# A change to a kernel

A Trainium2 kernel in raw Bass. Each change is traced through the code before it is run; then its result is given, and at the end why.

## The inputs

From the reference program:

~~~python
kernel_name = 'mk_recurrent_d1_jaxref_r4_e008f3'
_drawn_inputs = setup_inputs
def setup_inputs(seed: int=0):
    np.random.seed(seed)
    _w = jnp.asarray
    def _L0_attn_setup():
        import jax, jax.numpy as jnp
        import numpy as np
        D_MODEL = 256
        N_STATE = 256
        def _ssm_scan(A, B_x):
            a = jnp.broadcast_to(A, B_x.shape)
            def combine(c1, c2):
                a1, b1 = c1
                a2, b2 = c2
                return (a1 * a2, a2 * b1 + b2)
            _, h = jax.lax.associative_scan(combine, (a, B_x), axis=1)
            return h
        key = jax.random.key(seed)
        k_x, k_A, k_Bw, k_Bb, k_Cw, k_Cb = jax.random.split(key, 6)
        x = jax.random.normal(k_x, (8, 512, D_MODEL), dtype=jnp.float32)
        log_A = jax.random.normal(k_A, (N_STATE,), dtype=jnp.float32) * 0.1 - 1.0
        bnd_B = 1.0 / np.sqrt(D_MODEL)
        B_w = jax.random.uniform(k_Bw, (N_STATE, D_MODEL), minval=-bnd_B, maxval=bnd_B, dtype=jnp.float32)
        B_b = jax.random.uniform(k_Bb, (N_STATE,), minval=-bnd_B, maxval=bnd_B, dtype=jnp.float32)
        bnd_C = 1.0 / np.sqrt(N_STATE)
        C_w = jax.random.uniform(k_Cw, (D_MODEL, N_STATE), minval=-bnd_C, maxval=bnd_C, dtype=jnp.float32)
        C_b = jax.random.uniform(k_Cb, (D_MODEL,), minval=-bnd_C, maxval=bnd_C, dtype=jnp.float32)
        return {'x': x, 'log_A': log_A, 'B_w': B_w, 'B_b': B_b, 'C_w': C_w, 'C_b': C_b}
    _L0_attn_in = _L0_attn_setup()
    def _L0_ffn_setup():
        import jax, jax.numpy as jnp
        import numpy as np
        B, S, H, I, E, TOP_K = (1, 512, 256, 512, 8, 2)
        key = jax.random.key(seed)
        ks = jax.random.split(key, 6)
        x = jax.random.normal(ks[0], (B, S, H), dtype=jnp.float32)
        Wr = jax.random.normal(ks[1], (H, E), dtype=jnp.float32) * (1.0 / np.sqrt(H))
        br = jnp.zeros((E,), dtype=jnp.float32)
        W1 = jax.random.normal(ks[2], (E, H, I), dtype=jnp.float32) * (1.0 / np.sqrt(H))
        W3 = jax.random.normal(ks[3], (E, H, I), dtype=jnp.float32) * (1.0 / np.sqrt(H))
        W2 = jax.random.normal(ks[4], (E, I, H), dtype=jnp.float32) * (1.0 / np.sqrt(I))
        return {'x': x, 'Wr': Wr, 'br': br, 'W1': W1, 'W3': W3, 'W2': W2}
    _L0_ffn_in = _L0_ffn_setup()
    _d = {'L0_attn_x': _L0_attn_in['x'], 'L0_attn_log_A': _L0_attn_in['log_A'], 'L0_attn_B_w': _L0_attn_in['B_w'], 'L0_attn_B_b': _L0_attn_in['B_b'], 'L0_attn_C_w': _L0_attn_in['C_w'], 'L0_attn_C_b': _L0_attn_in['C_b'], 'L0_ffn_Wr': _L0_ffn_in['Wr'], 'L0_ffn_br': _L0_ffn_in['br'], 'L0_ffn_W1': _L0_ffn_in['W1'], 'L0_ffn_W3': _L0_ffn_in['W3'], 'L0_ffn_W2': _L0_ffn_in['W2']}
    _x0 = _d['L0_attn_x']
    _d['L0_attn_x'] = jax.random.normal(jax.random.fold_in(jax.random.key(seed), 1), (8, 1024, 256), dtype=_x0.dtype)
    del _x0
    return _d
def setup_inputs(seed=0):
    import zlib
    import numpy as np
    out = dict(_drawn_inputs(seed))
    spreads = {'L0_ffn_br': (0.0, 0.293)}
    factors = {'L0_attn_log_A': 64.0, 'L0_attn_B_b': 8.0, 'L0_attn_C_b': 6.491}
    for name, (base, spread) in spreads.items():
        noise = np.random.default_rng([zlib.crc32(name.encode()), seed]).standard_normal(out[name].shape)
        drawn = base * np.exp(spread * noise) if base else spread * noise
        out[name] = jnp.asarray(drawn.astype(out[name].dtype))
    for name, factor in factors.items():
        out[name] = (out[name] * factor).astype(out[name].dtype)
    return out
~~~

## The kernel

This version passes the check below. Parts that the changes do not touch are left out, as marked.

~~~python
from contextlib import ExitStack, contextmanager
import concourse.bass as bass
from concourse import mybir
P = 128
BATCH, SEQ, D = 8, 1024, 256
E, I = 8, 512
N_STATE = 256
EPS = 1e-5
T = BATCH * SEQ
TILES = T // P
CT = 4
CHUNKS = TILES // CT
CW = CT * P
KD = D // P
ROW = D + 2
KI = I // P
KN = N_STATE // P
TW = 2 * P
PAIR_TILES = 2 * T // TW
# ... lines 20 to 26 left out
W_COLS = 2 * KD * I + KI * D
W3_AT, W2_AT = KD * I, 2 * KD * I
W_PARTS = ((0, KD * I), (W3_AT, KD * I), (W2_AT, KI * D))
LO_AT = W2_AT
# ... lines 31 to 53 left out
def loop(eng, start, end, step):
    with eng.Fori(0, (end - start) // step) as n:
        yield n * step + start
def build(nc, x, log_A, B_w, B_b, C_w, C_b, Wr, br, W1, W3, W2, out):
    f32, f32r, bf16, i32 = mybir.dt.float32, mybir.dt.float32r, mybir.dt.bfloat16, mybir.dt.int32
    ALU, ACT, AX = mybir.AluOpType, mybir.ActivationFunctionType, mybir.AxisListType
    x_v = x.rearrange("b (j p) d -> p (b j) d", p=P)
    out_v = out.rearrange("b (j p) d -> p (b j) d", p=P)
    xn_rows = nc.dram_tensor("xn_rows", [T + TW, ROW], f32).ap()
    xn_v = xn_rows[0:T, 0:D].rearrange("(j p) d -> p j d", p=P)
    weights_v = xn_rows[0:T, D:ROW].rearrange("(j p) k -> p j k", p=P)
    y_rows = nc.dram_tensor("y_rows", [T + TW, D], f32).ap()
    y_v = y_rows[0:T, :].rearrange("(j p) d -> p j d", p=P)
    ctx = ExitStack()
    with ctx:
        def sb(name, shape, dt, where=ctx):
            return where.enter_context(nc.sbuf_tensor(name, shape, dt))
        def sem(name):
            return ctx.enter_context(nc.semaphore(name))
        x_kept = sb("x_kept", [P, LOADED_AGAIN[0] * CT, D], f32)
        h_sb = sb("h_sb", [P, BATCH * KN * SEQ], f32)
        ident = sb("ident", [P, P], f32)
        token_idx = sb("token_idx", [P, SLOT_TILES], i32)
        choice_of = sb("choice_of", [P, SLOT_TILES], f32)
        plan = sb("plan", [P, PLAN], i32)
        token_at = sb("token_at", [P, SLOT_TILES], i32)
        weights = sb("weights", [P, TILES, 2], f32)
        A_sb = sb("A_sb", [P, KN], f32)
        Bb_sb = sb("Bb_sb", [P, KN], f32)
        late_x = ExitStack()
        x_late = sb("x_late", [P, len(LOADED_AGAIN) * CT, D], f32, late_x)
        with ExitStack() as head:
            xnT = sb("xnT", [P, CHUNKS, KD, CW], f32, head)
            scratch = sb("scratch", [P, 2 * CT * D], f32, head)
            BwT = sb("BwT", [P, KD, N_STATE], f32, head)
            Wr_sb = sb("Wr_sb", [P, KD, E], f32, head)
            Wr_q = sb("Wr_q", [P, KD, Q], f32, head)
            stats = sb("stats", [P, 4, CT, 6], f32, head)
            meanvar = sb("meanvar", [P, CHUNKS, CT, 2], f32, head)
            rstd = sb("rstd", [P, CHUNKS, CT], f32, head)
            shift = sb("shift", [P, CHUNKS, CT], f32, head)
            br_sb = sb("br_sb", [P, E], f32, head)
            eps_sb = sb("eps_sb", [P, 1], f32, head)
            zero_bf = sb("zero_bf", [P, 2 * SLOT_TILES], bf16, head)
        with ExitStack() as mid:
# ... lines 99 to 109 stand in the diff
            ident_r = sb("ident_r", [P, P], f32r, mid)
        with ExitStack() as tail:
            pick = sb("pick", [P, P], f32r, tail)
            Cb_rows = sb("Cb_rows", [P, 2 * D], f32r, tail)
            Cb_raw = sb("Cb_raw", [P, D], f32, tail)
            Cw_raw = sb("Cw_raw", [P, KD, N_STATE], f32, tail)
            CwT = sb("CwT", [P, KN * D], f32, tail)
            pad_to_weights = sb("pad_to_weights", [P, W_COLS - 2 * KN * D - 3 * D - P], f32, tail)
            yy = sb("yy", [P, CHUNKS, CT * D], f32, tail)
        late_x.close()
        with ExitStack() as odd:
            odd_raw = sb("odd_raw", [P, W_COLS], f32, odd)
            odd_W = sb("odd_W", [P, 2 * W_COLS], f32r, odd)
            odd_xh = sb("odd_xh", [P, KD * P], f32r, odd)
            odd_xl = sb("odd_xl", [P, KD * P], f32r, odd)
            odd_h = sb("odd_h", [P, I], f32, odd)
            odd_hh = sb("odd_hh", [P, I], f32r, odd)
            odd_hl = sb("odd_hl", [P, I], f32r, odd)
            odd_y = sb("odd_y", [P, D], f32, odd)
            odd_y_low = sb("odd_y_low", [P, D], f32, odd)
            odd_xg = sb("odd_xg", [P, ROW], f32, odd)
        with ExitStack() as planning:
            odd_weights = sb("odd_weights", [P, 3 * W_COLS], f32, planning)
            plan_work = sb("plan_work", [P, 2 * KD * P + 3 * I], f32, planning)
        del pad_to_weights, odd_weights
        def x_of(c):
# ... lines 136 to 142 stand in the diff
            plan_cursor[0] += cols
            assert plan_cursor[0] <= plan_work.shape[1]
            return plan_work[:, at:at + cols]
        def xn_of(c):
            home = c - SECOND_USE + FIRST_USE if c >= SECOND_USE else c
            return h_sb[:, home * CT * D:(home + 1) * CT * D].rearrange("p (t d) -> p t d", t=CT)
        def wait_home(eng, c):
            if c == SECOND_USE:
                eng.wait_ge(xn_stored[FIRST_USE // 2], 32)
                eng.wait_ge(xnT_psum, FIRST_USE + CHUNKS - SECOND_USE)
        def wait_xn(eng, c):
            eng.wait_ge(xn_dve_ready, DVE_DONE[c])
            eng.wait_ge(xn_pool_ready, POOL_DONE[c])
            eng.wait_ge(xn_act_ready, ACT_DONE[c])
        zeros = xnT[:, 2, 0, 0:ROW]
        tab = [scratch[:, n * 512:(n + 1) * 512] for n in range(4)]
        cursor = [(BATCH - 1) * KN * SEQ]
        def late(cols, dt=f32):
            at = cursor[0]
            cursor[0] += cols
            assert cursor[0] <= BATCH * KN * SEQ
            v = h_sb[:, at:at + cols]
            return v if dt == f32 else v.bitcast(dt)
        Bw_raw = xnT[:, CHUNKS - 1, 0, :].rearrange("p (k d) -> p k d", k=KN)
        root, newton = xnT[:, CHUNKS - 1, 1, 0:TILES], xnT[:, CHUNKS - 1, 1, TILES:3 * TILES]
        before = late(P)
        ones = late(P)
        before_bf, ones_bf = late(P // 2, bf16), late(P // 2, bf16)
        iota_two = late(SLOT_TILES, bf16)
        iota_f = late(SLOT_TILES)
        token_val, edge_step = late(1), late(1)
        rank_desc = late(E)
        ENDS = PAIRS + 4
        slot_ends = tab[3][:, 2 * SLOT_TILES:2 * SLOT_TILES + ENDS]
        slot_ends_lo, slot_ends_hi = late(ENDS // 2, bf16), late(ENDS // 2, bf16)
        slot, edge = slot_ends[:, 0:PAIRS], slot_ends[:, PAIRS:ENDS]
        slot_lo, edge_lo = slot_ends_lo[:, 0:PAIRS], slot_ends_lo[:, PAIRS:ENDS]
        slot_hi, edge_hi = slot_ends_hi[:, 0:PAIRS], slot_ends_hi[:, PAIRS:ENDS]
        m1, m2 = late(TILES), late(TILES)
        key = tab[3][:, 512 - TILES:512]
        chosen = tab[3][:, 0:TILES * E // 2].bitcast(bf16)
        ends, starts, base = late(E), late(E), late(E)
        total_i = late(E, i32)
        logitsT = late(2 * CW)
        def one_hot_places(flat, tiles, cols):
            return flat[:, 0:tiles * 2 * cols].rearrange("p (n c k) -> p n c k", n=tiles, k=2)
# ... lines 189 to 209 left out
        bank = [ctx.enter_context(nc.psum_tensor(f"bank{n}", [P, 512], f32)) for n in range(8)]
# ... lines 211 to 213 left out
        ps_gate, ps_up, ps_xT, ps_y = (bank[0], bank[1]), (bank[2], bank[3]), bank[4], (bank[5], bank[7])
# ... lines 215 to 224 left out
        xn_dve_ready, xn_pool_ready, xn_act_ready = sem("xn_dve_ready"), sem("xn_pool_ready"), sem("xn_act_ready")
# ... lines 226 to 234 left out
        onehot_ready, onehot_used, table_psum, tables_ready = sem("onehot_ready"), sem("onehot_used"), sem("table_psum"), sem("tables_ready")
# ... lines 236 to 243 left out
        ident_r_ready = sem("ident_r_ready")
# ... lines 245 to 248 left out
        xT_psum, xh_ready, xl_ready = sem("xT_psum"), sem("xh_ready"), sem("xl_ready")
        gate_psum, up_psum, silu_ready, h_ready = sem("gate_psum"), sem("up_psum"), sem("silu_ready"), sem("h_ready")
        hh_ready, hl_ready = sem("hh_ready"), sem("hl_ready")
# ... lines 252 to 266 left out
        def w_part(n, low, of=W_sb):
            at, cols = W_PARTS[n]
            if n == 2:
                return of[:, 2 * at:2 * (at + cols)].rearrange("p (k s d) -> p k s d", k=KI, s=2)[:, :, low, :]
            return of[:, low * LO_AT + at:low * LO_AT + at + cols]
        def raw_part(n, of=raw):
            at, cols = W_PARTS[n]
            return of[:, at:at + cols].rearrange("p (k d) -> p k d", k=KI) if n == 2 else of[:, at:at + cols]
        W_v = (W1.rearrange("e (k p) i -> p e k i", p=P), W3.rearrange("e (k p) i -> p e k i", p=P),
               W2.rearrange("e (k p) d -> p e k d", p=P))
        def load_w(eng, n, e, to=raw):
            at, cols = W_PARTS[n]
            k = W_v[n].shape[2]
            source = W_v[n][:, e, :, :] if isinstance(e, int) else W_v[n][:, bass.ds(e, 1), :, :].rearrange("p e k i -> p (e k) i")
            return eng.dma_start(to[:, at:at + cols].rearrange("p (k i) -> p k i", k=k), source)
# ... lines 282 to 285 left out
        def _(eng):
# ... lines 287 to 297 left out
            def zero_rows():
# ... lines 299 to 302 left out
                for rows in (xn_rows, y_rows):
                    cols = rows.shape[1]
                    eng.dma_start(rows[T:T + TW, :].rearrange("(t p) d -> p t d", p=P),
                                  zeros[:, 0:cols].unsqueeze(1).broadcast_to([P, 2, cols])).then_inc(rows_zeroed, 16)
# ... lines 307 to 323 left out
            for n, (at, cols, b) in enumerate(LAST_PARTS):
                t, j = slice(at // D, (at + cols) // D), (CHUNKS - 1) * CT + at // D
                eng.wait_ge(out_ready, 2 * CHUNKS - 1 + n)
                eng.dma_start(out_v[:, j:j + cols // D, :], x_of(CHUNKS - 1)[:, t, :]).then_inc(out_stored, 16)
            eng.wait_ge(out_stored, 16 * (CHUNKS - 1 + len(LAST_PARTS)))
        @block.gpsimd
        def _(eng):
# ... lines 331 to 357 left out
            for c in range(CHUNKS):
                wait_apart(eng, rstd_ready, LN_GROUP[c] + 1)
                wait_home(eng, c)
                for t in POOL_TILES[c]:
                    last = eng.tensor_scalar(xn_of(c)[:, t, :], x_of(c)[:, t, :], meanvar[:, c, t, 0:1], rstd[:, c, t:t + 1],
                                             ALU.subtract, ALU.mult)
# ... lines 364 to 372 left out
            eng.tensor_tensor(w2, w2, w1, ALU.subtract).then_inc(weights_ready, 1)
            eng.wait_ge(pairs_ready, 1)
            def count(out, numbers, limits):
                n = numbers.shape[1]
                each = compared[:, 0:n * E].rearrange("p (n e) -> p n e", e=E)
                link(eng.tensor_tensor(each, numbers.unsqueeze(2).broadcast_to([P, n, E]),
                                       limits.unsqueeze(1).broadcast_to([P, n, E]), ALU.subtract))
# ... lines 380 to 395 left out
            def switches_of(a, b):
                now, just_now = switches[:, a + 1:b + 1], switches[:, a:b]
                switched = plan_f[:, SWITCH_AT + a:SWITCH_AT + b]
                link(eng.tensor_tensor(switched, now, just_now, ALU.subtract))
# ... lines 400 to 404 left out
            link(eng.tensor_tensor(pair_starts, pair_ends, pairs, ALU.subtract))
# ... lines 406 to 431 left out
            eng.tensor_tensor(token_step, token_step, trash, ALU.subtract).then_inc(token_step_ready, 1)
# ... lines 433 to 446 left out
            def odd_experts():
                link(eng.tensor_tensor(odds_before, odd_ends, odd_of, ALU.subtract))
# ... lines 449 to 456 left out
                link(eng.tensor_tensor(same, place.unsqueeze(2).broadcast_to([P, E, E]), place_of.unsqueeze(1).broadcast_to([P, E, E]), ALU.subtract))
# ... lines 458 to 489 left out
            def add_rows(rows, y):
                return eng.indirect_dma_start(out=y_rows, out_offset=rows, in_=y, in_offset=None, bounds_check=T + TW - 1, oob_is_err=True,
# ... lines 492 to 534 left out
        def _(eng):
# ... lines 536 to 540 left out
            def keep_xnT(c):
                eng.wait_ge(xnT_psum, c + 1)
                for k in range(KD):
                    last = eng.activation(xnT[:, c, k, :], bank[c % 2 * 2 + k][:, :], ACT.Copy)
                last.then_inc(xnT_ready, 1)
            def keep_logits(g):
# ... lines 547 to 549 left out
                eng.activation(logitsT[:, g % 2 * CW:(g % 2 + 1) * CW], ps_logitsT[:, :], ACT.Copy).then_inc(logitsT_ready, 1)
# ... lines 551 to 569 left out
            eng.activation(BwT[:, :, :], bank[5][:, :].rearrange("p (k n) -> p k n", k=KD), ACT.Copy).then_inc(BwT_ready, 1)
            eng.wait_ge(small_loaded, 64)
            eng.activation(Wr_q[:, :, 0:E], Wr_sb[:, :, :], ACT.Copy).then_inc(Wr_ready, 1)
# ... lines 573 to 597 left out
            keep_logits(CHUNKS // 4 - 1)
            for m in range(KN):
                keep_bx(BX_EARLY - 1, m)
            for pos in range(BX_EARLY, BX_BEFORE):
                if pos == BX_EARLY + 1:
                    eng.wait_ge(top2_ready, 2)
                    eng.activation(weights[:, :, 1], m2, ACT.Exp).then_inc(ratio_ready, 1)
                if pos == BX_EARLY + 2:
                    eng.activation(A_sb[:, :], A_sb[:, :], ACT.Sigmoid).then_inc(A_ready, 1)
                    eng.activation(shift[:, 0, 0:1], eps_sb[:, :], ACT.Silu)
                    eng.wait_ge(weights_ready, 1)
                    eng.dma_start(weights_v, weights[:, :, :], allow_slow_non_contiguous=True).then_inc(w_stored, 16)
                for m in range(KN):
                    keep_bx(pos, m)
            for pos in range(BX_BEFORE, BX_AFTER):
                for m in range(KN):
                    keep_bx(pos, m)
            def high(n):
                eng.activation(w_part(n, 0), raw_part(n), ACT.Copy).then_inc(w_high[n], 1)
            def switch_at(i):
                if isinstance(i, int) and i == XG_RING:
                    eng.wait_ge(plan_ready, 6)
                return planned(eng, SWITCH_AT + i, E - 1)
            def load_next(n, switch):
                e = planned(eng, PAIR_EXPERT_AT + switch, E - 1)
                wait_apart(eng, w_low[n], switch)
                load_w(eng, n, e).then_inc(raw_loaded[n], 16)
            def high_if(switch, n):
                with eng.If(switch > 0):
                    eng.wait_ge(raw_loaded[n], switch * 16 + 16)
                    high(n)
                    for m in ((), (0, 1), (2,))[n]:
                        load_next(m, switch + 1)
            eng.wait_ge(xn_dve_ready, DVE_DONE[CHUNKS - 1])
            eng.wait_ge(xn_pool_ready, POOL_DONE[CHUNKS - 1])
            eng.activation(ident_r[:, :], ident[:, :], ACT.Copy).then_inc(ident_r_ready, 1)
            eng.wait_ge(table_psum, 1)
            for n in range(3):
                eng.wait_ge(raw_loaded[n], 16)
                high(n)
            eng.wait_ge(tables_ready, 1)
            eng.wait_ge(choice_ready, 1)
            eng.wait_ge(plan_ready, 4)
            for pos in range(BX_AFTER, CHUNKS - 1):
                for m in range(KN):
                    keep_bx(pos, m)
# ... lines 644 to 650 stand in the diff
                eng.wait_ge(gate_psum, 2 * i + (n + 1))
                eng.activation(hbuf[:, n * 512:(n + 1) * 512], ps_gate[n][:, :], ACT.Silu).then_inc(silu_ready, 1)
            def h_high(i, r, n):
                eng.wait_ge(h_ready, 2 * i + (n + 1))
                eng.activation(hh[:, r, n * 512:(n + 1) * 512], hbuf[:, n * 512:(n + 1) * 512], ACT.Copy).then_inc(hh_ready, 1)
            def keep_y_low(i):
                eng.wait_ge(slot_weighed, i + 1)
                for t in range(2):
                    eng.activation(y_low[:, t, :], ps_y[t][:, D:2 * D], ACT.Identity, scale=w_slot[:, bass.ds(2 * i + t, 1)]).then_inc(y_low_ready, 1)
            def keep_C():
                eng.wait_ge(c_loaded, 48)
                eng.wait_ge(rows_cleared, 1)
                eng.activation(Cb_rows[CB_ROWS[1]:CB_ROWS[1] + 1, 0:D], Cb_raw[CB_ROWS[1]:CB_ROWS[1] + 1, :], ACT.Copy).then_inc(Cb_hi_ready, 1)
                for n in range(2):
                    eng.activation(Cb_rows[0:1, n * D:(n + 1) * D], Cb_raw[0:1, :], ACT.Copy).then_inc(Cb_ready, 1)
                eng.wait_ge(CwT_psum, 1)
                eng.activation(CwT[:, :], bank[6][:, :], ACT.Copy).then_inc(CwT_ready, 1)
            def odd_load(j):
                wait_apart(eng, odd_plan_ready, 1)
                if not isinstance(j, int) or j:
                    wait_apart(eng, odd_w_low, 3 * j)
                e = planned(eng, ODD_EXPERT_AT + j, E - 1)
                for n in range(3):
                    load_w(eng, n, e, odd_raw).then_inc(odd_raw_loaded, 16)
            def odd_high(j, n):
                eng.wait_ge(odd_raw_loaded, 48 * j + 48)
                eng.activation(w_part(n, 0, odd_W), raw_part(n, odd_raw), ACT.Copy).then_inc(odd_w_high, 1)
            def odd_piece(n, j):
                if n == 4:
                    eng.wait_ge(odd_xT_psum, j + 1)
                    eng.activation(odd_xh[:, :], ps_odd[:, 0:KD * P], ACT.Copy).then_inc(odd_xh_ready, 1)
                elif n in (5, 6):
                    eng.wait_ge(odd_up_psum, 2 * j + (n - 4))
                    eng.activation(odd_h[:, (n - 5) * D:(n - 4) * D], ps_odd[:, 0:D], ACT.Silu).then_inc(odd_silu_ready, 1)
                elif n == 7:
                    eng.wait_ge(odd_hT_psum, j + 1)
                    eng.activation(odd_hh[:, :], ps_odd[:, :], ACT.Copy).then_inc(odd_hh_ready, 1)
            def odd_keep_y_low(j):
                eng.wait_ge(odd_weighed, j + 1)
                eng.wait_ge(odd_done, j + 1)
                eng.activation(odd_y_low[:, :], ps_odd[:, D:2 * D], ACT.Identity, scale=w_slot[:, 2 * PAIR_TILES:2 * PAIR_TILES + 1]).then_inc(odd_y_low_ready, 1)
            def expert_step(i, n, y=True, gate=True, xT=True, odd=None, odd_ended=None):
                r = n % 2
                if y:
                    switch = switch_at(i)
                if xT:
                    switch_next = switch_at(i + 2)
                if y:
                    eng.wait_ge(tile_done, i)
                    keep_y_low(i - 1)
                    high_if(switch, 2)
                if odd_ended is not None:
                    odd_keep_y_low(odd_ended)
# ... lines 704 to 722 left out
            x_high(0, first_xh)
# ... lines 724 to 763 left out
        def _(eng):
# ... lines 765 to 804 left out
            def scale_one():
                while scaled[0] < can_scale[0] and not DVE_TILES[scaled[0]]:
                    scaled[0] += 1
                if scaled[0] < can_scale[0]:
                    c = scaled[0]
                    wait_home(eng, c)
                    for t in DVE_TILES[c]:
                        last = eng.tensor_scalar(xn_of(c)[:, t, :], x_of(c)[:, t, :], meanvar[:, c, t, 0:1], rstd[:, c, t:t + 1],
                                                 ALU.subtract, ALU.mult)
# ... lines 814 to 837 left out
            def top2(a, b):
# ... lines 839 to 849 left out
                eng.tensor_tensor(m2[:, at], m2[:, at], m1[:, at], ALU.subtract).then_inc(top2_ready, 1)
# ... lines 851 to 864 left out
            link(eng.tensor_tensor(T3, T0, counts, ALU.subtract))
# ... lines 866 to 870 left out
            link(eng.tensor_tensor(starts, ends, halves_of, ALU.subtract))
# ... lines 872 to 891 left out
            def one_hots(out, index, tiles, cols):
                iota = iota_two[:, 0:2 * cols].rearrange("p (c k) -> p c k", k=2).unsqueeze(1).broadcast_to([P, tiles, cols, 2])
                two = index.rearrange("p (n k) -> p n k", k=2).unsqueeze(2).broadcast_to([P, tiles, cols, 2])
# ... lines 895 to 899 left out
                def compare_hi():
                    one_hots(R_ring[r], slot_hi[:, at], BATCH_TILES, SLOT_TILES)
                link(one_hots(L_ring[r], slot_lo[:, at], BATCH_TILES, P), compare_hi)
                flat = L_ring[r].rearrange("p n c k -> p (n c k)")
                eng.tensor_scalar(flat, flat, token_val, None, ALU.mult).then_inc(onehot_ready, 1)
            def edge_tiles():
                one_hots(edge_R, edge_hi, 2, SLOT_TILES)
            link(one_hots(edge_L, edge_lo, 2, P), edge_tiles)
            last_edges = edge_L[:, 1, :, 1]
            eng.tensor_scalar(last_edges, last_edges, edge_step, None, ALU.mult).then_inc(edges_ready, 1)
            batch(0)
            eng.wait_ge(hist_psum, 1)
            eng.tensor_copy(hist, ps_hist[:, 0:SLOT_TILES]).then_inc(hist_ready, 1)
            batch(1)
            batch(2)
            eng.wait_ge(cum_psum, 1)
            link(eng.tensor_tensor_scan(t0, ones[:, 0:1].broadcast_to([P, SLOT_TILES]), ps_cum[:, SLOT_TILES:2 * SLOT_TILES], 0.0, ALU.mult, ALU.add))
            link(eng.tensor_tensor(t0, t0, ps_cum[:, SLOT_TILES:2 * SLOT_TILES], ALU.subtract))
            eng.tensor_tensor(cum, t0, ps_cum[:, 0:SLOT_TILES], ALU.add).then_inc(cum_ready, 1)
            for b in range(3, BATCHES):
                batch(b)
            eng.wait_ge(token_step_ready, 1)
            eng.wait_ge(table_psum, 1)
            first, second = ps_val[:, 0:SLOT_TILES], ps_val[:, SLOT_TILES:2 * SLOT_TILES]
            link(eng.tensor_copy(val, first))
            link(eng.tensor_tensor(val, val, second, ALU.add))
            link(eng.scalar_tensor_tensor(out=t0, in0=val, scalar=1.0, in1=token_step, op0=ALU.is_ge, op1=ALU.mult))
            link(eng.tensor_tensor(val, val, trash, ALU.add))
            eng.tensor_tensor(token_idx[:, :], t0, val, ALU.add).then_inc(tables_ready, 1)
            eng.tensor_scalar(choice_of[:, :], second, 1.0, None, ALU.is_ge).then_inc(choice_ready, 1)
            def low(n):
                eng.tensor_tensor(w_part(n, 1), raw_part(n), w_part(n, 0).bitcast(f32), ALU.subtract).then_inc(w_low[n], 1)
            def switch_at(i):
                if isinstance(i, int) and i == XG_RING:
                    eng.wait_ge(plan_ready, 6)
                return planned(eng, SWITCH_AT + i, E - 1)
            def low_if(switch, n):
                with eng.If(switch > 0):
                    eng.wait_ge(w_high[n], switch + 1)
                    low(n)
            def weigh(at, rows, column):
                return eng.scalar_tensor_tensor(out=w_slot[:, at], in0=rows[:, D + 1:D + 2], scalar=choice_of[:, bass.ds(column, 1)],
                                                in1=rows[:, D:D + 1], op0=ALU.mult, op1=ALU.add)
            def x_low(i, q, high=xh, low=xl):
                if isinstance(i, int) and i == XG_RING:
# ... lines 945 to 951 stand in the diff
            odd_slot = slice(2 * PAIR_TILES, 2 * PAIR_TILES + 1)
            def odd_low(j, n):
                eng.wait_ge(odd_w_high, 3 * j + (n + 1))
                eng.tensor_tensor(w_part(n, 1, odd_W), raw_part(n, odd_raw), w_part(n, 0, odd_W).bitcast(f32), ALU.subtract).then_inc(odd_w_low, 1)
            def odd_piece(n, j):
                if n == 4:
                    if isinstance(j, int):
                        eng.wait_ge(odd_plan_ready, 2)
                    column = planned(eng, COLUMN_AT + PAIR_TILES + j, SLOT_TILES - 1)
                    eng.wait_ge(odd_xh_ready, j + 1)
                    eng.tensor_tensor(odd_xl[:, :], ps_odd[:, 0:KD * P], odd_xh[:, :].bitcast(f32), ALU.subtract).then_inc(odd_xl_ready, 1)
                    weigh(odd_slot, odd_xg, column).then_inc(odd_weighed, 1)
                elif n in (5, 6):
                    half = odd_h[:, (n - 5) * D:(n - 4) * D]
                    eng.wait_ge(odd_silu_ready, 2 * j + (n - 4))
                    eng.tensor_tensor(half, half, ps_odd[:, D:2 * D], ALU.mult).then_inc(odd_h_ready, 1)
                elif n == 7:
                    eng.wait_ge(odd_hh_ready, j + 1)
                    eng.tensor_tensor(odd_hl[:, :], ps_odd[:, :], odd_hh[:, :].bitcast(f32), ALU.subtract).then_inc(odd_hl_ready, 1)
            def odd_add_y(j):
                eng.wait_ge(odd_y_low_ready, j + 1)
                if not isinstance(j, int) or j:
                    eng.wait_ge(odd_stored, 16 * j)
                eng.scalar_tensor_tensor(out=odd_y[:, :], in0=ps_odd[:, 0:D], scalar=w_slot[:, odd_slot], in1=odd_y_low[:, :], op0=ALU.mult,
                                         op1=ALU.add).then_inc(odd_y_ready, 1)
            def mul_up(i, n):
                eng.wait_ge(silu_ready, 2 * i + (n + 1))
                eng.wait_ge(up_psum, 2 * i + (n + 1))
                half = hbuf[:, n * 512:(n + 1) * 512]
                eng.tensor_tensor(half, half, ps_up[n][:, :], ALU.mult).then_inc(h_ready, 1)
            def h_low(i, r, n):
                cols = slice(n * 512, (n + 1) * 512)
                eng.wait_ge(hh_ready, 2 * i + (n + 1))
                eng.tensor_tensor(hl[:, r, cols], hbuf[:, cols], hh[:, r, cols].bitcast(f32), ALU.subtract).then_inc(hl_ready, 1)
            def add_y(i, r, stored):
                for t in range(2):
                    eng.wait_ge(y_low_ready, 2 * i + (t + 1))
                    if stored is not None and t == 0:
                        eng.wait_ge(y_stored[r], stored)
                    last = eng.scalar_tensor_tensor(out=y_sb[:, r, t, :], in0=ps_y[t][:, 0:D], scalar=w_slot[:, bass.ds(2 * i + t, 1)],
                                                    in1=y_low[:, t, :], op0=ALU.mult, op1=ALU.add)
                last.then_inc(y_ready, 1)
            def expert_step(i, n, stored=None, switched=True, w2=True, gate=True, xT=True, odd=None, odd_ended=None):
                r = n % 2
                if switched:
                    low_if(switch_at(i), 2)
                if w2:
                    add_y(i - 1, 1 - r, stored)
                if odd_ended is not None:
                    odd_add_y(odd_ended)
                if odd is not None:
                    odd_piece(n, odd)
                if not gate:
                    return
                if xT:
                    switch_next = switch_at(i + 2)
                mul_up(i + 1, 0)
                if xT:
                    low_if(switch_next, 0)
                mul_up(i + 1, 1)
                if xT:
                    x_low(i + 2, (n + 2) % XG_RING)
                h_low(i + 1, 1 - r, 0)
                if xT:
                    low_if(switch_next, 1)
                h_low(i + 1, 1 - r, 1)
                if odd is not None and n in (2, 3, 4):
                    odd_low(odd, n - 2)
            eng.wait_ge(first_asked, 1)
            for n in range(2):
                eng.wait_ge(w_high[n], 1)
                low(n)
            eng.wait_ge(choice_ready, 1)
            eng.wait_ge(plan_ready, 4)
            def count(out, numbers, limits, scratch):
                n, of = numbers.shape[1], limits.shape[1]
                each = scratch[:, 0:n * of].rearrange("p (n e) -> p n e", e=of)
                link(eng.tensor_tensor(each, numbers.unsqueeze(2).broadcast_to([P, n, of]), limits.unsqueeze(1).broadcast_to([P, n, of]), ALU.is_ge))
                eng.tensor_reduce(out, each, AX.X, ALU.add).then_inc(counts_ready, 1)
            switch = switch_at(0)
            for n in range(2):
                low_if(switch, n)
            x_low(0, 0, first_xh, first_xl)
# ... lines 1035 to 1040 left out
            low(2)
# ... lines 1042 to 1088 left out
            link(eng.tensor_tensor(Cb_rows[low_row, D:2 * D], Cb_raw[low_row, :], Cb_rows[low_row, 0:D].bitcast(f32), ALU.subtract))
            eng.tensor_tensor(Cb_rows[low_row, 0:D], Cb_raw[low_row, :], Cb_rows[low_row, 0:D].bitcast(f32), ALU.subtract).then_inc(Cb_ready, 1)
            expert_step(last, GROUP - 1, 16 * (last - 7) + in_ring(GROUP - 1), gate=False, xT=False)
            add_y(last, 1, 16 * (last - 7) + in_ring(GROUP))
            def apply(c, at, cols, b, done):
                two = yy[:, c, at:at + cols]
                eng.wait_ge(s_psum, done)
                eng.tensor_tensor(two, two, bank[b][:, 0:cols], ALU.mult).then_inc(u_ready, 1)
            def add_x(c, at, cols, done):
# ... lines 1098 to 1100 left out
                x_g = x_of(c).rearrange("p t d -> p (t d)")[:, at:at + cols]
                eng.tensor_tensor(x_g, yy[:, c, at:at + cols], x_g, ALU.add).then_inc(out_ready, 1)
# ... lines 1103 to 1111 left out
            for n, (at, cols, b) in enumerate(LAST_PARTS):
                apply(c, at, cols, b, 2 * c + 1 + n)
                if n == 0:
                    add_x(c - 1, 512, 512, 2 * c)
                add_x(c, at, cols, 2 * c + 1 + n)
        @block.tensor
        def _(eng):
            eng.wait_ge(consts_ready, 1)
            eng.wait_ge(bw_loaded, 16)
            for k in range(KD):
# ... lines 1122 to 1124 left out
            def transpose_xn(c):
# ... lines 1126 to 1128 left out
                for k in range(KD):
# ... lines 1130 to 1132 left out
            def router(g):
# ... lines 1134 to 1138 left out
                for k in range(KD):
                    for q in range(4):
                        last = eng.matmul(ps_logitsT[q * Q:(q + 1) * Q, :], Wr_q[:, k, :], xnT[:, 4 * g + q, k, :],
                                          start=k == 0, stop=k == KD - 1)
# ... lines 1143 to 1151 left out
            def bx_half(pos, m, between=lambda n: None, ks=range(KD)):
# ... lines 1153 to 1161 left out
                for k in ks:
                    last = eng.matmul(bank[b][:, :], BwT[:, k, m * P:(m + 1) * P], xnT[:, c, k, :], start=k == 0, stop=k == KD - 1)
                    if k == KD - 1:
                        last.then_inc(bx_psum, 1)
                    between(m * KD + k)
# ... lines 1167 to 1196 left out
            eng.wait_ge(slots_ready, 1)
            for g in range(4):
                last = eng.transpose(ps_edges[:, g * P:(g + 1) * P], tab[0][:, g * P:(g + 1) * P], ident[:, :])
            last.then_inc(edges_psum, 1)
            bx_half(BX_EARLY + 3, 1)
            make_bx(BX_EARLY + 4)
            eng.wait_ge(edges_ready, 1)
            for g in range(4):
                last = eng.matmul(ps_hist[:, 0:SLOT_TILES], edge_L[:, g // 2, :, g % 2], edge_R[:, g // 2, :, g % 2], start=g == 0, stop=g == 3)
            last.then_inc(hist_psum, 1)
            eng.matmul(ps_val[:, 0:2 * SLOT_TILES], zero_bf[:, 0:P], zero_bf[:, :], start=True, stop=False)
            def cumulate():
                eng.wait_ge(hist_ready, 1)
                eng.matmul(ps_cum[:, 0:SLOT_TILES], before, hist, start=True, stop=False)
                eng.matmul(ps_cum[:, 0:SLOT_TILES], ident[:, :], hist, start=False, stop=True)
                eng.matmul(ps_cum[:, SLOT_TILES:2 * SLOT_TILES], ones, hist, start=True, stop=True).then_inc(cum_psum, 1)
            def invert(b):
                eng.wait_ge(onehot_ready, b + 1)
                for n in range(BATCH_TILES):
                    for k in range(2):
                        last = eng.matmul(ps_val[:, k * SLOT_TILES:(k + 1) * SLOT_TILES], L_ring[b % OH_RING][:, n, :, k],
                                          R_ring[b % OH_RING][:, n, :, k], start=False, stop=False)
                last.then_inc(onehot_used, 1)
            for pos in range(BX_BEFORE, BX_AFTER):
                def some_batches(n):
                    at, of = (pos - BX_BEFORE) * KN * KD + n, (BX_AFTER - BX_BEFORE) * KN * KD
                    for b in range(at * BATCHES // of, (at + 1) * BATCHES // of):
                        invert(b)
                        if b == 0:
                            cumulate()
                make_bx(pos, between=some_batches)
            eng.matmul(ps_val[:, 0:2 * SLOT_TILES], zero_bf[:, 0:P], zero_bf[:, :], start=False, stop=True).then_inc(table_psum, 1)
            for pos in range(BX_AFTER, CHUNKS - 1):
                make_bx(pos)
            bx_half(CHUNKS - 1, 0)
            def transpose_x(r, loaded):
                eng.wait_ge(xg_loaded[r], loaded)
                for k in range(KD):
                    for t in range(2):
                        last = eng.transpose(ps_xT[:, k * TW + t * P:k * TW + (t + 1) * P].bitcast(f32r),
                                             xg[:, r, t, k * P:(k + 1) * P].bitcast(f32r), ident_r[:, :])
                last.then_inc(xT_psum, 1)
            def product(o, w_at, done, high_x=xh, low_x=xl):
                for m in range(KI):
                    part = o[m // 2][:, m % 2 * TW:(m % 2 + 1) * TW]
# ... lines 1242 to 1248 stand in the diff
                    if m % 2:
                        last.then_inc(done, 1)
            def gate(i):
                eng.wait_ge(silu_ready, 2 * i)
                eng.wait_ge(xl_ready, i + 1)
                product(ps_gate, 0, gate_psum)
            def up(i):
                eng.wait_ge(h_ready, 2 * i)
                eng.wait_ge(hl_ready, 2 * i)
                product(ps_up, W3_AT, up_psum)
            def down(i, r, first=False):
                eng.wait_ge(hl_ready, 2 * i + 2)
                if first:
                    eng.wait_ge(h_ready, 3)
                else:
                    eng.wait_ge(y_ready, i)
                for t in range(2):
                    for k in range(KI):
                        at = 2 * (W2_AT + k * D)
                        h_h, h_l = (h[:, r, k * TW + t * P:k * TW + (t + 1) * P] for h in (hh, hl))
                        eng.matmul(ps_y[t][:, :], h_h, W_sb[:, at:at + 2 * D], start=k == 0, stop=False)
                        last = eng.matmul(ps_y[t][:, 0:D], h_l, W_sb[:, at:at + D], start=False, stop=k == KI - 1)
                last.then_inc(tile_done, 1)
            def odd_transpose_x(j):
                eng.wait_ge(odd_xg_loaded, 16 * j + 16)
                if not isinstance(j, int) or j:
                    eng.wait_ge(odd_y_ready, j)
                for k in range(KD):
                    last = eng.transpose(ps_odd[:, k * P:(k + 1) * P].bitcast(f32r), odd_xg[:, k * P:(k + 1) * P].bitcast(f32r), ident_r[:, :])
                last.then_inc(odd_xT_psum, 1)
            def odd_gate_up(j, half):
                if half:
                    eng.wait_ge(odd_h_ready, 2 * j + 1)
                else:
                    eng.wait_ge(odd_xl_ready, j + 1)
                    eng.wait_ge(odd_w_low, 3 * j + 2)
                for n, w_at in enumerate((0, W3_AT)):
                    part = ps_odd[:, n * D:(n + 1) * D]
                    for k in range(KD):
                        at = w_at + k * I + half * D
                        x_h, x_l = odd_xh[:, k * P:(k + 1) * P], odd_xl[:, k * P:(k + 1) * P]
                        high, low = odd_W[:, at:at + D], odd_W[:, LO_AT + at:LO_AT + at + D]
                        eng.matmul(part, x_h, high, start=k == 0, stop=False)
                        eng.matmul(part, x_h, low, start=False, stop=False)
                        last = eng.matmul(part, x_l, high, start=False, stop=k == KD - 1)
                last.then_inc(odd_up_psum, 1)
            def odd_transpose_h(j):
                eng.wait_ge(odd_h_ready, 2 * j + 2)
                for k in range(KI):
                    last = eng.transpose(ps_odd[:, k * P:(k + 1) * P], odd_h[:, k * P:(k + 1) * P], ident[:, :])
                last.then_inc(odd_hT_psum, 1)
            def odd_down(j):
                eng.wait_ge(odd_hl_ready, j + 1)
                eng.wait_ge(odd_w_low, 3 * j + 3)
                for k in range(KI):
                    at = 2 * (W2_AT + k * D)
                    eng.matmul(ps_odd[:, :], odd_hh[:, k * P:(k + 1) * P], odd_W[:, at:at + 2 * D], start=k == 0, stop=False)
                    last = eng.matmul(ps_odd[:, 0:D], odd_hl[:, k * P:(k + 1) * P], odd_W[:, at:at + D], start=False, stop=k == KI - 1)
                last.then_inc(odd_done, 1)
            def odd_piece(n, j):
                if n == 3:
                    odd_transpose_x(j)
                elif n in (4, 5):
                    odd_gate_up(j, n - 4)
                elif n == 6:
                    odd_transpose_h(j)
                elif n == 7:
                    odd_down(j)
            def transpose_C():
                eng.wait_ge(c_loaded, 48)
                eng.wait_ge(odd_y_ready, ODD_TILES)
                for m in range(KN):
                    for k in range(KD):
# ... lines 1322 to 1327 left out
            eng.wait_ge(xl_ready, 1)
            product(ps_gate, 0, gate_psum, first_xh, first_xl)
            transpose_x(1, 32)
            eng.wait_ge(bx_ready, 2 * CHUNKS)
            product(ps_up, W3_AT, up_psum, first_xh, first_xl)
# ... lines 1333 to 1352 left out
            def states_out(c):
                h_g = h_half(c // 2 * 2, c % 2)
                last_chunk = c == CHUNKS - 1
                for n, (at, cols, b) in enumerate(LAST_PARTS if last_chunk else ((0, 2 * D, S_BANKS[c % 4][0]), (2 * D, 2 * D, S_BANKS[c % 4][1]))):
# ... lines 1357 to 1359 left out
                    eng.matmul(bank[b][:, 0:cols], pick[:, :], Cb_rows[:, 0:cols], start=True, stop=False)
                    for t in range(at // D, (at + cols) // D):
                        o = bank[b][:, t * D - at:(t + 1) * D - at]
                        for m in range(KN):
                            last = eng.matmul(o, h_g[:, m, t * P:(t + 1) * P], CwT[:, m * D:(m + 1) * D],
                                              start=False, stop=(t + 1) * D == at + cols and m == KN - 1)
# ... lines 1366 to 1391 left out
~~~

## The check

Each version is built for the chip and then run in the instruction-level simulator with its race detector on. The run must end, and the outputs must be finite and agree with the reference within bounds. A version can fail by a data race, a semaphore race, a deadlock, NaN or inf, wrong values, a read of memory that it has not written, or a refusal by the build. The simulator fills memory that was never written with NaN and refuses most reads of bytes that still belong to an earlier tile.

## Change 1, to the kernel above

~~~diff
--- before.py
+++ after.py
@@ -99,11 +99,8 @@
             raw = sb("raw", [P, W_COLS], f32, mid)
             W_sb = sb("W_sb", [P, 2 * W_COLS], f32r, mid)
             xg = sb("xg", [P, XG_RING, 2, ROW], f32, mid)
-            xh = sb("xh", [P, KD * TW], f32r, mid)
-            xl = sb("xl", [P, KD * TW], f32r, mid)
             hbuf = sb("hbuf", [P, KI * TW], f32, mid)
-            hh = sb("hh", [P, 2, KI * TW], f32r, mid)
-            hl = sb("hl", [P, 2, KI * TW], f32r, mid)
+            parts = sb("parts", [P, 5488], f32r, mid)
             y_sb = sb("y_sb", [P, Y_RING, 2, D], f32, mid)
             y_low = sb("y_low", [P, 2, D], f32, mid)
             w_slot = sb("w_slot", [P, SLOT_TILES], f32, mid)
@@ -136,7 +133,14 @@
             first = LOADED_AGAIN[0]
             x_c, at = (x_kept, c) if c < first else (x_late, c - first)
             return x_c[:, at * CT:(at + 1) * CT, :]
-        first_xh, first_xl = (odd_W[:, n * KD * TW:(n + 1) * KD * TW] for n in range(2))
+        X_STEP, H_STEP = 288, 1040
+        def x_part(at):
+            return parts[:, at:at + KD * X_STEP].rearrange("p (k n) -> p k n", k=KD)[:, :, 0:TW]
+        def h_part(at):
+            return parts[:, at:at + 2 * H_STEP].rearrange("p (r n) -> p r n", r=2)[:, :, 0:KI * TW]
+        xh, xl = x_part(32), x_part(672)
+        hh, hl = h_part(1232), h_part(3408)
+        first_xh, first_xl = (odd_W[:, n * KD * TW:(n + 1) * KD * TW].rearrange("p (k n) -> p k n", k=KD) for n in range(2))
         plan_cursor = [0]
         def plan_place(cols):
             at = plan_cursor[0]
@@ -644,7 +648,7 @@
             keep_bx(CHUNKS - 1, 0)
             def x_high(i, to=xh):
                 eng.wait_ge(xT_psum, i + 1)
-                eng.activation(to[:, :], ps_xT[:, :], ACT.Copy).then_inc(xh_ready, 1)
+                eng.activation(to, ps_xT[:, :].rearrange("p (k n) -> p k n", k=KD), ACT.Copy).then_inc(xh_ready, 1)
             def silu(i, n):
                 if not isinstance(i, int) or i:
                     eng.wait_ge(hl_ready, 2 * i + (n - 1))
@@ -945,7 +949,7 @@
                     eng.wait_ge(plan_ready, 6)
                 column = planned(eng, COLUMN_AT + i, SLOT_TILES - 2)
                 eng.wait_ge(xh_ready, i + 1)
-                eng.tensor_tensor(low[:, :], ps_xT[:, :], high[:, :].bitcast(f32), ALU.subtract).then_inc(xl_ready, 1)
+                eng.tensor_tensor(low, ps_xT[:, :].rearrange("p (k n) -> p k n", k=KD), high.bitcast(f32), ALU.subtract).then_inc(xl_ready, 1)
                 for t in range(2):
                     last = weigh(bass.ds(2 * i + t, 1), xg[:, q, t, :], column + t)
                 last.then_inc(slot_weighed, 1)
@@ -1242,7 +1246,7 @@
                     for k in range(KD):
                         at = w_at + k * I + m * P
                         high, low = W_sb[:, at:at + P], W_sb[:, LO_AT + at:LO_AT + at + P]
-                        x_h, x_l = high_x[:, k * TW:(k + 1) * TW], low_x[:, k * TW:(k + 1) * TW]
+                        x_h, x_l = high_x[:, k, :], low_x[:, k, :]
                         eng.matmul(part, high, x_h, start=k == 0, stop=False)
                         eng.matmul(part, low, x_h, start=False, stop=False)
                         last = eng.matmul(part, high, x_l, start=False, stop=k == KD - 1)
~~~

### Trace

1. The diff, in order.
 - Allocation in `mid`: `xh`, `xl`, `hh`, `hl` go (512+512+2048+2048 = 5120 columns). One `parts` of 5488 f32r columns comes after `hbuf`, so `hbuf`, `y_sb`, `y_low`, `w_slot`, `ident_r` change address.
 - Views: `x_part(32)`, `x_part(672)`, `h_part(1232)`, `h_part(3408)`; `first_xh`/`first_xl` become 3-D views of `odd_W`.
 - `x_high` (ScalarE) and `x_low` (VectorE): 3-D operands over `ps_xT`, bank 4.
 - `product` (TensorE): `high_x[:, k, :]` in place of a column slice.
 - No semaphore is altered.

2. Do the views inside `parts` overlap? `xh` holds 32..288 and 320..576. `xl` slices 672..1248 but keeps 672..928 and 960..1216. `hh` holds 1232..2256 and 2272..3296. `hl` holds 3408..4432 and 4448..5472, its slice ending at 5488, exactly the width. The `xl` slice passes 1232, but its last 32 columns are dropped by `[:, :, 0:TW]`. Disjoint.

3. Do producers and consumers name the same bytes? `x_high` writes [128, 2, 256] from 512 PSUM columns, k outer. `product` reads `[:, 0, :]` and `[:, 1, :]`, each 256 contiguous columns. `hh[:, r, n*512:(n+1)*512]` stays within 1024, and `down` reads up to column 1024. `first_xh` is `odd_W` columns 0..512 and `first_xl` 512..1024 as before. Values agree.

4. Are the operands legal? Dim 0 is still the partition step, with a later step of 288 elements inside one row, as the Trainium skill requires of an SBUF operand (SBUF page). `x_low` has one PSUM input and one SBUF input, within the PSUM page's limit of one PSUM tensor. Nothing refused here.

5. What lies under the moved tensors? `head`, `mid` and `tail` are opened and closed in turn on the same space, so their tensors overlay one another, and semaphores must order the uses. `pad_to_weights` shows the layout being lined up by addition. Columns are counted from the common start. Constants left out must be inferred: `r = n % 2` indexing `y_sb[:, r]` gives `Y_RING` 2; the forms fit `XG_RING` 4, `Q` 32, `SLOT_TILES` 2·64+8 = 136.

6. `head`: `xnT` 0..16384, `scratch` ..18432, `BwT` ..18944, `Wr_sb` ..18960, `Wr_q` ..19024, `stats` ..19120, `meanvar` ..19248, `rstd` ..19312, `shift` ..19376, `br_sb` ..19384, `eps_sb` to 19385 (19392 if padded to 32 bytes), `zero_bf` 272 bf16 = 136 columns, about 19392..19528.

7. `mid` before: `raw` 0..3072, `W_sb` ..9216, `xg` 4·2·258 ..11280, `xh` ..11792, `xl` ..12304, `hbuf` ..13328, `hh` ..15376, `hl` ..17424, `y_sb` ..18448, `y_low` ..18960, `w_slot` ..19096, `ident_r` 19096..19224.
 The inference checks itself: old `ident_r` lies on `stats` and `meanvar`, and the lines before its write are `eng.wait_ge(xn_dve_ready, DVE_DONE[CHUNKS - 1])` and `eng.wait_ge(xn_pool_ready, POOL_DONE[CHUNKS - 1])`, whose engines read `meanvar` in `tensor_scalar`. With `XG_RING` 3 it would have sat on `BwT`, still read by later `bx_half` matmuls.

8. `mid` after: `hbuf` 11280..12304, `parts` ..17792, `y_sb` ..18816, `y_low` ..19328, `w_slot` ..19464, `ident_r` 19464..19592. The tail of `mid` moved up 368 columns, and `ident_r` now lies on about 19464..19528 of `zero_bf`, then free space.

9. Who reads `zero_bf`, and is the `ident_r` write ordered after it? TensorE reads it twice: the opening `eng.matmul(ps_val..., zero_bf[:, 0:P], zero_bf[:, :], start=True, stop=False)` and, after the `BX_BEFORE..BX_AFTER` loop, the same operands with `stop=True` and `.then_inc(table_psum, 1)`. ScalarE does `eng.activation(ident_r[:, :], ident[:, :], ACT.Copy).then_inc(ident_r_ready, 1)` and only on the next line `eng.wait_ge(table_psum, 1)`. The wait that would order them stands after the write.

10. Does an earlier ScalarE wait cover the read? ScalarE ran `keep_bx(pos, m)` for all positions below `BX_AFTER`, which can follow `bx_psum` for the last pair. On TensorE that increment belongs to the k=1 matmul at m=1; then `between(m * KD + k)` runs the last `invert` batch, waiting on `onehot_ready`, and only then comes the closing matmul. So ScalarE can be past every bx copy while the closing matmul has not issued. `xn_dve_ready` and `xn_pool_ready` concern normalisation, much earlier. Nothing printed orders the two.

11. What would the bytes do? The stationary operand is the first 128 bf16, columns 19392..19456, just below `ident_r`; only part of the moving operand is overwritten, with finite identity bits. Zero weights times those give zero, so values could survive. The unordered read and write over the same SBUF bytes remain.

12. `w_slot` on `shift`, `br_sb`, `eps_sb` and the start of `zero_bf`: VectorE writes it in `x_low`, after its own `eng.wait_ge(table_psum, 1)`. ScalarE's last read of `eps_sb` precedes `weights_ready` in its queue, far before `xh_ready`. That overlay is ordered. `y_low` on `stats`..`rstd` is written after the first `tile_done`, far later.

13. Space, in columns: `x_kept` plus `x_late` 16384, `h_sb` 16384, `ident` 128, three tables of 136, `weights` and small ones 132, `PLAN` unprinted, perhaps 160; sum about 33212. With `mid` at 19592 this is near 52804 columns, 211216 bytes, against about 212992 usable. The peak was `head` at 19528 and grows about 64 columns, 256 bytes. It appears to fit, though `PLAN` is not shown.

14. `tail`: `yy` covers 3072..19456; the shifted `y_sb` and `y_low` lie beneath chunks 14 and 15. The lines ordering the first `yy` writes are left out, so nothing rests on that.

15. Weighing: the views, values and operands hold. The likely first failure is the race detector meeting the `ident_r` copy against the closing read of `zero_bf`, whose order came from placement rather than a semaphore. Remaining doubt lies in the inferred ring sizes and the tight space total. The forecast is a data race.

Verdict before the run: it fails with a data race (chance of passing: 17 in 100).

### Result

The version failed with a data race.

~~~text
RaceCondition: Single-core race (core 0)
WRITE(ident_r) without proper synchronization with prior op READ(zero_bf) which is PE instruction #381, but this WRITE is only synchronized with PE instructions through #372.
Prior Instruction I-11036 :  PE Matmult out=[dt.float32@bank7_set:[[512, 128], [1, 272]]] in=[dt.bfloat16@zero_bf_set:[[272, 128], [1, 272]], dt.bfloat16@zero_bf_set:[[272, 128], [1, 128]]] start_tensor_calc=False stop_tensor_calc=True tile_size=(128, 128) tile_position=(0, 0)  update:S[table_psum]++1
Current Instruction I-2927 : ACT Activation wait:S[xn_pool_ready]>=15 out=[dt.float32r@ident_r_set:[[128, 128], [1, 128]]] in=[dt.float32@ident_set:[[128, 128], [1, 128]], 0, 1, 0] func=ActivationFunctionType.Copy  update:S[ident_r_ready]++1
~~~

## Trying a fix

Steps 8 to 10 found this fault: the WRITE(ident_r) is step 9's ScalarE copy, and the READ(zero_bf), PE instruction #381, is its closing matmul; synchronization reaches only #372. The repair puts the existing `table_psum` wait before the copy.

~~~diff
--- before.py
+++ after.py
@@ -635,6 +635,6 @@
             eng.wait_ge(xn_dve_ready, DVE_DONE[CHUNKS - 1])
             eng.wait_ge(xn_pool_ready, POOL_DONE[CHUNKS - 1])
+            eng.wait_ge(table_psum, 1)
             eng.activation(ident_r[:, :], ident[:, :], ACT.Copy).then_inc(ident_r_ready, 1)
-            eng.wait_ge(table_psum, 1)
             for n in range(3):
                 eng.wait_ge(raw_loaded[n], 16)
~~~

The closing matmul itself increments `table_psum`, so its read of `zero_bf` is complete before the copy starts. ScalarE already waited there, so no count or address changes. A deadlock would need TensorE to wait on `ident_r_ready` before that matmul; its transposes with `ident_r` come later, so this is unlikely. The remaining risk is another overlay moved by `parts`, such as `hl` on `scratch` or `hbuf` on `xnT`, ordered by left-out lines. A pass is likely. Chance of passing: 82 in 100.

The patched version passed the check.

The pass confirms that waiting for `table_psum` before the copy removes the race, and that none of the other moved overlays fails the check; the patched version was not run on a chip. The patch cures the fault, giving up the copy's overlap with PE instructions #373 to #381, the last of which is the closing matmul. `parts` moves only later tensors: `hbuf` moved because `xh` and `xl` left. Where TensorE waits on `ident_r_ready` was a guess. Another repair would place `ident_r` off `zero_bf`.

## Why change 1 failed

A write into bytes reused from a closed scope must be ordered after every earlier read of them; the rule comes from the message. Before the change the placement kept `ident_r` off `zero_bf`, and the two normalisation waits that precede the copy ordered it after the printed VectorE and Pool reads of `meanvar`, on which, by step 7's columns, it then lay in part; the lines that read `stats` are left out. No wait on the closing matmul was needed there.

On a chip the result would likely survive (not run): the overlap misses the stationary 128 columns, which are zero if the left-out memset is as named, and 0 or 1 patterns times zero add zero.

The trace in hindsight. The forecast of a data race was right. Steps 8 to 10 decided it.

Step 13's "sum about 33212" is false: 32768 + 128 + 408 + 132 + the guessed 160 is 33596, so the total is about 53200 columns, or about 212800 bytes, not 211216. The build accepted it, which settles the space doubt.

Step 12's "`y_low` on `stats`..`rstd`" is incomplete: 18816..19328 also covers the end of `BwT`, `Wr_sb`, `Wr_q` and the first 16 columns of `shift`. The patched version keeps that layout and passed.

Steps 5 to 8 inferred `XG_RING`, `Q` and `Y_RING`; the 272-column operand confirms `SLOT_TILES` 136. Step 14 left the order of the first `yy` writes open, because those lines are left out; the pass shows no race there.

To carry over. When a resized buffer shifts tensors in space reused from a closed scope, recompute which tensors each moved tensor shares bytes with, and check that the later tensor's writes there are ordered, directly or through other waits, after the earlier tensor's reads and writes.
